# A change to a kernel

A Trainium2 kernel in raw Bass. Each change is traced through the code before it is run; then its result is given, and at the end why.

## The inputs

From the reference program:

~~~python
kernel_name = 'mk_hybrid_d1_jaxref_r8_06bdb6'
~~~

The reference program's inputs, by name, type and shape:

~~~text
L0_attn_a_x: float32 [4, 1024, 128]
L0_attn_a_Wq: float32 [128, 128]
L0_attn_a_Wk: float32 [128, 128]
L0_attn_a_Wv: float32 [128, 128]
L0_attn_a_Wo: float32 [128, 128]
L0_attn_a_bo: float32 [128]
L0_attn_a_planes_T: float32 [8, 32]
L0_attn_a_protos_T: float32 [4, 16]
L0_attn_a_logit_temp: float32 []
L0_attn_b_t_k: float32 [128, 128]
L0_attn_b_t_v: float32 [128, 128]
L0_attn_b_t_q: float32 [128, 128]
L0_attn_b_W1: float32 [32, 128]
L0_attn_b_b1: float32 [32]
L0_attn_b_W2: float32 [128, 32]
L0_attn_b_b2: float32 [128]
L0_ffn_router_weight: float32 [32, 128]
L0_ffn_router_bias: float32 [32]
L0_ffn_gate_w: float32 [32, 64, 128]
L0_ffn_up_w: float32 [32, 64, 128]
L0_ffn_down_w: float32 [32, 128, 64]
L0_ffn_shared_gate_w: float32 [128, 128]
L0_ffn_shared_up_w: float32 [128, 128]
L0_ffn_shared_down_w: float32 [128, 128]
~~~

## The kernel

This version passes the check below. Parts that the changes do not touch are left out, as marked.

~~~python
from contextlib import ExitStack
import numpy as np
import concourse.bass as bass
from concourse import mybir
F32 = mybir.dt.float32
F32R = mybir.dt.float32r
BF16 = mybir.dt.bfloat16
ALU = mybir.AluOpType
ACT = mybir.ActivationFunctionType
AX = mybir.AxisListType
ds = bass.ds
P = 128
NB = 4
NI = 8
GT = 4
GN = GT * P
NG = NB * NI // GT
HEADS, HD = 16, 8
TABLES, BITS, CORNERS = 8, 4, 16
NP = TABLES * BITS
S = TABLES * CORNERS
# ... lines 22 to 28 left out
LR = 1e-3
RH = 32
LOWEST = -3.0e38
SMALL = 30.0
class Chain:
    def __init__(self, eng, sem, per_turn=0, turn=0):
        self.eng, self.sem, self.base, self.n, self.per_turn = eng, sem, turn * per_turn, 0, per_turn
    def step(self, ins):
        self.n += 1
        ins.then_inc(self.sem, 1)
        self.eng.wait_ge(self.sem, self.base + self.n)
    def close(self):
        assert self.n == self.per_turn, (self.n, self.per_turn)
def apart(eng, tick):
    eng.sem_inc(tick, 1)
# ... lines 44 to 50 left out
def build(nc, A, out, stages=4):
    top = ExitStack()
    with top:
        def mk(ctx):
            return (lambda n, s, d: ctx.enter_context(nc.sbuf_tensor(n, s, d)),
                    lambda n: ctx.enter_context(nc.semaphore(n)))
        sb, sem = mk(top)
        PS = top.enter_context(nc.psum_tensor("PS", [P, 8, 512], F32))
        x = sb("x", [P, NB * NI + GT, P], F32)
        ident = sb("ident", [P, P], F32)
# ... lines 61 to 64 left out
        ticks = {n: sem(n) for n in ("tick", "tickp", "tickt")}
# ... lines 66 to 75 left out
def split_experts(nc, A, mk, raw, W, rbias, sel):
    ctx = ExitStack()
    with ctx:
        sb, sem = mk(ctx)
# ... lines 80 to 83 left out
        def _(sp):
            sp.dma_start(selF[:], A["sel"]).then_inc(s_w, 16)
            sp.dma_start(rbias[:], A["rbias"].partition_broadcast(P)).then_inc(s_w, 16)
        @block.scalar
        def _(a):
            for n in "gud":
                a.activation(W[n + "H"][:], raw[n][:], ACT.Copy).then_inc(s_h, 1)
# ... lines 91 to 98 left out
def attention(nc, A, mk, x, ident, PS, raw, rwH, rwL, ticks):
    ctx = ExitStack()
    with ctx:
        sb0, sem = mk(ctx)
        def sb(n, shape, d=F32):
            return sb0("a_" + n, shape, d)
# ... lines 105 to 112 left out
        half_neg, rstd, var_e = (sb(n, [P, GT]) for n in ("hn", "rstd", "vare"))
        xn = sb("xn", [P, GT, P])
# ... lines 115 to 140 left out
        s_x0, s_x, s_w, s_wc, s_m1, s_raw, s_rawd, s_temp = (
            sem("a_" + n) for n in ("x0", "x", "w", "wc", "m1", "raw", "rawd", "temp"))
# ... lines 143 to 146 left out
        TPB, PJ, BK, NV = (PS[:, n, :] for n in (0, 1, 6, 7))
# ... lines 148 to 151 left out
        def after(eng, name, value):
            if not isinstance(value, int) or value > 0:
                eng.wait_ge(s[name], value)
        def tokens(g):
            return x[:, ds(g * GT, GT), :].rearrange("p i f -> p (i f)")
        def spread(n, first, last, total=16):
# ... lines 158 to 160 left out
        OUT = 13
# ... lines 162 to 173 left out
        NW = 7
        WC = 1 + HC + 3 + 6 + 2 * 5
        @block.sync
        def _(sp):
            xi = A["x"].rearrange("b (p i) d -> p b i d", i=NI)
            sp.dma_start(x[:, 0:NI, :], xi[:, 0]).then_inc(s_x0, 16)
            sp.dma_start(ident[:], A["ident"]).then_inc(s_x0, 16)
            sp.dma_start(temp[:, 0:1], A["temp"].partition_broadcast(P)).then_inc(s_w, 16)
            sp.dma_start(msk[:], A["msk"]).then_inc(s_w, 16)
            sp.dma_start(bound[:, 0:BITS * CORNERS], A["protos"].rearrange("k r -> (k r)").unsqueeze(0)).then_inc(s_w, 16)
            sp.dma_start(wo[:], A["woT"]).then_inc(s_w, 16)
            sp.dma_start(bo[:], A["bo"].partition_broadcast(P)).then_inc(s_w, 16)
            for b in range(1, NB):
                sp.dma_start(x[:, b * NI:(b + 1) * NI, :], xi[:, b]).then_inc(s_x, 16)
            sp.dma_start(rw[:], A["rwT"]).then_inc(s_x, 16)
            for name in "udg":
                if name == "g":
                    sp.wait_ge(s_rawd, 1)
                sp.dma_start(raw[name][:], A["w_" + name]).then_inc(s_raw, 16)
            sp.wait_ge(s_raw, 48)
        def project_pool_rstd(g, G):
            after(g, "stat", G + 1)
            apart(g, s["tickp"])
            g.tensor_scalar(var_e[:], mv[:, :, 1], LN_EPS, None, ALU.add).then_inc(s["pc"], 1)
            g.wait_ge(s["pc"], G + 1)
            g.tensor_tensor(rstd[:], var_e[:], half_neg[:], ALU.pow).then_inc(s["rstd"], 1)
# ... lines 200 to 204 left out
        def _(g):
# ... lines 206 to 208 left out
            g.memset(x[:, NB * NI:, :], 0.0).then_inc(s_m1, 1)
# ... lines 210 to 212 left out
            g.wait_ge(s_w, 16 * NW)
            for c in range(NC):
                project_pool_low(g, 0, 0, c)
            def step(half, z, buckets, attends):
                G = 2 * half + z
                if attends:
                    x4 = x[:, ds((G - 2) * GT, GT), :]
                    g.tensor_tensor(x4, x4, bo[:].unsqueeze(1).to_broadcast([P, GT, P]), ALU.add).then_inc(s["xb"], 1)
                if not buckets:
                    return
                for n in range(16):
                    g.wait_ge(s["ri"], 16 * G + (n + 1))
                    after(g, "bk", 16 * G + (n - 3))
                    g.tensor_tensor(pn[:, n % 4, :].rearrange("p (q r) -> p q r", r=CORNERS),
                                    ee[:, n % 4, :].rearrange("p (q r) -> p q r", r=CORNERS),
                                    ri[:, n % 4, :].unsqueeze(2).to_broadcast([P, 32, CORNERS]),
                                    ALU.mult).then_inc(s["pn"], 1)
                    if n == 1:
                        project_pool_rstd(g, G + 1)
                    if 7 <= n < 11:
                        project_pool_low(g, G + 1, 1 - z, n - 7)
            pipeline(g, step)
        @block.scalar
        def _(a):
            a.dma_start(raws[:, 1024:], A["w_a"][:, 1024:]).then_inc(s_w, 16)
            a.dma_start(raws[:, 0:1024], A["w_a"][:, 0:1024]).then_inc(s_w, 16)
            def high_x(G, z):
                a.wait_ge(s["xt"], G + 1)
                a.activation(xH[:, z, :], PJ, ACT.Copy).then_inc(s["xh"], 1)
# ... lines 242 to 245 left out
            def keys(G, i):
                a.wait_ge(s["kp"], 4 * G + (i + 1))
                a.activation(kv[:, i, :, :], TPB.rearrange("p (h k) -> p h k", k=32), ACT.Copy).then_inc(s["kc"], 1)
            def high_q(G, c):
                a.wait_ge(s["qp"], 4 * G + (c + 1))
                after(a, "qs", 4 * G + c)
                a.activation(qH[:], PJ, ACT.Copy).then_inc(s["qh"], 1)
            def step(half, z, buckets, attends, guarded):
                G = 2 * half + z
                H = G - 2
                for n in range(16):
                    if attends and z == 0 and n == 0:
                        a.wait_ge(s["bk"], 16 * G)
                        a.activation(bT[:], BK, ACT.Copy).then_inc(s["bt"], 1)
                    if buckets:
                        if guarded:
                            a.wait_ge(s["d"], 16 * G + (n + 1))
                            src = dd[:, n % 2, :]
                        else:
                            a.wait_ge(s["lg"], 16 * G + (n + 1))
                            src = LG(n)
                        after(a, "pn", 16 * G + (n - 3))
                        a.activation(ee[:, n % 4, :], src, ACT.Exp).then_inc(s["e"], 1)
                    if buckets:
                        if n == 5:
                            high_x(G + 1, 1 - z)
                        if 7 <= n < 11:
                            planes(G + 1, 1 - z, n - 7)
                    if buckets and 1 <= n <= GT:
                        keys(G, n - 1)
                    if attends:
                        for m in spread(n, *A3):
                            a.wait_ge(s["ss"], 16 * H + (m + 1))
                            if m >= 8:
                                a.wait_ge(s["pv"], 4 * H + (m // 4 - 1))
                            a.activation(e2[:, m // 4 % 2, m % 4, :], SC(m), ACT.Exp, scale=float(HD) ** -0.5).then_inc(s["e2"], 1)
                            if m % 4 == 2 and m >= 6:
                                numerators(a, H, m // 4 - 1)
                        if n == A3[1]:
                            numerators(a, H, NC - 1)
                    if n < 4 and (attends and (buckets or z == 0) or z == 1 and buckets):
                        high_q(G - 1, n)
                if attends:
                    a.wait_ge(s["ht"], H + 1)
                    a.activation(oT[:], TPB, ACT.Copy).then_inc(s["oc"], 1)
            def numerators(a, H, c):
                a.wait_ge(s["pv"], 4 * H + (c + 1))
                a.activation(nT[:, c, :], NV, ACT.Copy).then_inc(s["nc"], 1)
            a.wait_ge(s_w, 16 * NW)
# ... lines 295 to 305 left out
        def _(v):
            def stats(G):
                for i in range(GT):
                    last = v.bn_stats(st[:, i, :], x[:, ds(G * GT + i, 1), :].rearrange("p o f -> p (o f)"))
                last.then_inc(s["st"], 1)
            def stats2(G):
# ... lines 312 to 315 left out
                last.then_inc(s["stat"], 1)
            def norm(G):
                v.wait_ge(s["rstd"], G + 1)
                for i in range(GT):
                    last = v.tensor_scalar(xn[:, i, :], x[:, ds(G * GT + i, 1), :].rearrange("p o f -> p (o f)"),
                                           mv[:, i, 0:1], rstd[:, i:i + 1], ALU.subtract, ALU.mult)
                last.then_inc(s["xn"], 1)
# ... lines 323 to 328 left out
            def stack_q(G, z, c):
                v.wait_ge(s["qh"], 4 * G + (c + 1))
                v.scalar_tensor_tensor(qs[:, z, c, :], qH[:].bitcast(F32), msk[:, 0:1], PJ,
                                       ALU.mult, ALU.add).then_inc(s["qs"], 1)
            def sums(G, n):
                v.wait_ge(s["e"], 16 * G + (n + 1))
                v.tensor_reduce(sm[:, n % 2, :], ee[:, n % 4, :].rearrange("p (q r) -> p q r", r=CORNERS),
                                AX.X, ALU.add).then_inc(s["sm"], 1)
# ... lines 337 to 339 left out
            def step(half, z, buckets, attends, guarded):
                G = 2 * half + z
                H = G - 2
                def outputs(i):
                    bank = (TPB, NV)[i % 2].rearrange("p (h k) -> p h k", k=32)
                    v.wait_ge(s["ot"], 4 * H + (i + 1))
                    v.reciprocal(rden[:, i, :], bank[:, :, HD]).then_inc(s["rd"], 1)
                    v.wait_ge(s["rd"], 4 * H + (i + 1))
                    v.tensor_tensor(on[:, i, :].rearrange("p (h d) -> p h d", d=HD), bank[:, :, 0:HD],
                                    rden[:, i, :].unsqueeze(2).to_broadcast([P, HEADS, HD]),
                                    ALU.mult).then_inc(s["on"], 1)
                for n in range(16):
                    if attends and z == 0 and n == 0:
                        stack_keys(half)
                    if buckets:
                        if guarded:
                            lg = LG(n).rearrange("p (q r) -> p q r", r=CORNERS)
                            v.wait_ge(s["lg"], 16 * G + (n + 1))
                            v.tensor_reduce(mx[:, n % 2, :], lg, AX.X, ALU.max).then_inc(s["mb"], 1)
# ... lines 359 to 374 left out
                    if attends:
# ... lines 376 to 387 left out
                        for m in spread(n, *A3):
                            if m % 4 == 0:
                                c = m // 4
                                v.wait_ge(s["nmt"], 4 * H + (c + 1))
                                v.tensor_tensor(qs[:, z, c, :], qs[:, z, c, :].bitcast(F32), TPB,
                                                ALU.add).then_inc(s["qf"], 1)
# ... lines 394 to 399 left out
                if attends:
# ... lines 401 to 403 left out
                    v.tensor_tensor(tokens(H), NV, tokens(H), ALU.add).then_inc(s["x"], 1)
            def stack_keys(half):
# ... lines 406 to 416 left out
                v.tensor_copy(bv[:, :, 0:HD],
                              TPB.rearrange("p (h k) -> p h k", k=32)[:, :, 24:32]).then_inc(s["bv"], 1)
# ... lines 419 to 426 left out
            v.wait_ge(s_w, 16 * NW)
# ... lines 428 to 432 left out
            b0, b1, b2, b3 = bound[:, 0:n], bound[:, n:2 * n], bound[:, 2 * n:2 * n + CORNERS], bound[:, 2 * n + CORNERS:]
# ... lines 434 to 439 left out
            v.sem_inc(s_temp, 1)
            v.wait_ge(s["rstd"], 1)
# ... lines 442 to 447 left out
            v.wait_ge(s_x, 16 * NB)
            split_rows(v, c, rwH[:], rwL[:], rw[:])
            v.sem_inc(s_rawd, 1)
            v.sem_inc(s["x"], 1)
# ... lines 452 to 459 left out
        def _(t):
            def transpose_x(G):
                t.wait_ge(s["xn"], G + 1)
                after(t, "qs", 4 * (G - 1))
                after(t, "af", 4 * G)
                apart(t, s["tickt"])
                for i in range(GT):
                    last = t.transpose(PJ[:, P * i:P * i + P], xn[:, i, :], ident[:])
                last.then_inc(s["xt"], 1)
# ... lines 469 to 475 left out
            def keys(G, z, i):
# ... lines 477 to 479 left out
                three_pass(t, TPB, (xH[:, z, tok], xL[:, z, tok]), (wkvH[:], wkvL[:])).then_inc(s["kp"], 1)
# ... lines 481 to 495 left out
            def step(half, z, buckets, attends):
                G = 2 * half + z
                H = G - 2
                def add(n):
# ... lines 500 to 516 left out
                def outputs(i):
                    bank = (TPB, NV)[i % 2]
# ... lines 519 to 587 left out
                if attends:
# ... lines 589 to 591 left out
                    last.then_inc(s["ht"], 1)
# ... lines 593 to 605 left out
            t.wait_ge(s_w, 16 * NW)
# ... lines 607 to 612 left out
def ffn(nc, A, mk, ticks, tag, x, ident, W, rwH, rwL, rbias, sel, PS, out=None, s_done=None):
    ctx = ExitStack()
    with ctx:
        sb0, sem = mk(ctx)
        def sb(n, shape, d):
            return sb0(tag + n, shape, d)
        identb = sb("identb", [P, P], BF16)
        st, mv = sb("st", [P, GT, 6], F32), sb("mv", [P, GT, 2], F32)
        half_neg, rstd, var_e = (sb(n, [P, GT], F32) for n in ("hn", "rstd", "vare"))
        xn = sb("xn", [P, GT, P], F32)
# ... lines 623 to 644 left out
        TPB, Y = PS[:, 0, :], PS[:, 7, :]
# ... lines 646 to 649 left out
        def bank(name, u, z):
# ... lines 651 to 653 left out
        def reuse(eng, name, k, u):
            if not isinstance(k, int) or k >= 3:
                eng.wait_ge(s[name], k - 2 + (u % NU < 2))
# ... lines 657 to 662 left out
        if out is not None:
            @block.sync
            def _(sp):
                o = out.rearrange("b (p i) d -> p b i d", i=NI)
                per = NI // GT
                for g in range(NG):
                    sp.wait_ge(s["iv"], g + 4)
                    tiles = slice(GT * (g % per), GT * (g % per) + GT)
                    sp.dma_start(o[:, g // per, tiles], x[:, g * GT:(g + 1) * GT, :]).then_inc(s_done, 16)
                sp.wait_ge(s_done, 16 * NG)
        @block.gpsimd
        def _(p):
            p.memset(half_neg[:], -0.5).then_inc(s["init"], 1)
            p.wait_ge(s["init"], 1)
            def prologue(g):
                p.wait_ge(s["stat"], g + 1)
                apart(p, s["tickp"])
                p.tensor_scalar(var_e[:], mv[:, :, 1], LN_EPS, None, ALU.add).then_inc(s["init"], 1)
                p.wait_ge(s["init"], g + 2)
                p.tensor_tensor(rstd[:], var_e[:], half_neg[:], ALU.pow).then_inc(s["rstd"], 1)
# ... lines 683 to 696 left out
        def _(a):
            def copy_x(g, z):
                a.wait_ge(s["xt"], g + 1)
                a.activation(xH[:, z, :], TPB, ACT.Copy).then_inc(s["xh"], 1)
# ... lines 701 to 703 left out
            def copy_w(g, z):
                a.wait_ge(s["wt"], g + 1)
                a.activation(wT[:, z, :], TPB[0:96, :].bitcast(BF16)[:, 0:GN], ACT.Copy).then_inc(s["wtc"], 1)
            def silu(g, u, z):
# ... lines 708 to 711 left out
                a.activation(sg[:, (u + z) % 2, :], bank("G", u, z), ACT.Silu).then_inc(s["sg"], 1)
            def high(g, u, z):
# ... lines 714 to 716 left out
                a.activation(bH[:, n, :], bt[:, n, :], ACT.Copy).then_inc(s["bh"], 1)
            def copy_y(g):
                a.wait_ge(s["dn"], g * NU + NU)
                a.activation(yT[:], Y, ACT.Copy).then_inc(s["yt"], 1)
# ... lines 721 to 743 left out
        def _(v):
# ... lines 745 to 748 left out
            PER = 27
            def parts(g, z):
                c = Chain(v, s["vc"], PER, g)
                xg = tokens(g)
                def stats():
                    for i in range(GT):
                        last = v.bn_stats(st[:, i, :], x[:, ds(g * GT + i, 1), :].rearrange("p o f -> p (o f)"))
                    c.step(last)
                    apart(v, s["tick"])
                    for i in range(GT):
                        last = v.bn_aggr(mv[:, i, :], st[:, i, :])
                    last.then_inc(s["stat"], 1)
                def norm():
                    v.wait_ge(s["rstd"], g + 1)
                    for i in range(GT):
                        last = v.tensor_scalar(xn[:, i, :], x[:, ds(g * GT + i, 1), :].rearrange("p o f -> p (o f)"),
                                               mv[:, i, 0:1], rstd[:, i:i + 1], ALU.subtract, ALU.mult)
                    last.then_inc(s["xn"], 1)
                def low_x():
                    v.wait_ge(s["xh"], g + 1)
                    v.tensor_tensor(xL[:, z, :], TPB, xH[:, z, :].bitcast(F32), ALU.subtract).then_inc(s["xl"], 1)
                def logits():
# ... lines 771 to 774 left out
                    v.tensor_tensor(lgs[:], near0[:], lg[:], ALU.add).then_inc(s["lgs"], 1)
# ... lines 776 to 805 left out
                def experts():
# ... lines 807 to 811 left out
                    c.step(v.tensor_scalar(cand[:, :, 0:EXPERTS], cand[:, :, 0:EXPERTS], 0.0, None, ALU.add))
                def best_experts():
                    apart(v, s["tick"])
# ... lines 815 to 818 left out
                def chosen():
                    apart(v, s["tick"])
# ... lines 821 to 823 left out
                def weights():
                    c.step(v.scalar_tensor_tensor(wgt[:], esel[:, :, 0:EXPERTS], -LOWEST, sc[:], ALU.is_equal,
                                                  ALU.mult))
                    c.step(v.tensor_reduce(den[:], wgt[:], AX.X, ALU.add))
                    c.step(v.tensor_scalar(den[:], den[:], 1e-20, None, ALU.add))
                    c.step(v.reciprocal(rden[:], den[:]))
                    c.step(v.scalar_tensor_tensor(w[:], rden[:].unsqueeze(2).to_broadcast([P, GT, EXPERTS]),
                                                  ROUTE_SCALE, wgt[:], ALU.mult, ALU.mult))
                def thirds():
# ... lines 833 to 837 left out
                    assert c.n == PER, c.n
                return [stats, norm, low_x, logits, recip, scores, best_first, best_second, groups, group_mask, experts,
                        best_experts, chosen, weights, thirds]
            def hidden(g, u, z):
# ... lines 842 to 849 left out
                v.tensor_tensor(bt[:, buf(u), :] if shared else at[:, n, :], sg[:, n, :], bank("U", u, z),
                                ALU.mult).then_inc(s["a"], 1)
            def add_y(g):
                v.wait_ge(s["yo"], g + 1)
                xg = tokens(g).rearrange("p i f -> p (i f)")
                v.tensor_tensor(xg, TPB, xg, ALU.add).then_inc(s["iv"], 1)
                v.wait_ge(s["iv"], g + 4)
            def weigh(g, u, z):
                k, n = g * NU + u, (u + z) % 2
                v.wait_ge(s["a"], k + 1)
                if u == UNITS:
                    v.wait_ge(s["b"], k)
                    v.sem_inc(s["b"], 1)
                else:
                    v.wait_ge(s["WB"], g * UNITS + (u + (u < UNITS)))
                    reuse(v, "bl", k, u)
                    v.tensor_tensor(bt[:, buf(u), :], at[:, n, :], bank("WB", u, z), ALU.mult).then_inc(s["b"], 1)
            def main(g, before, more, z):
                after = {}
                if more:
                    for u, part in zip(PART_AT, parts(g + 1, 1 - z)):
                        after.setdefault(u, []).append(part)
                for u in range(1, NU + more):
# ... lines 873 to 881 left out
                if not more:
# ... lines 883 to 888 left out
        def _(t):
            def transpose_x(g):
                t.wait_ge(s["xn"], g + 1)
                for i in range(GT):
                    last = t.transpose(TPB[:, P * i:P * i + P], xn[:, i, :], ident[:])
                last.then_inc(s["xt"], 1)
            def route(g, z):
                t.wait_ge(s["xl"], g + 1)
                for i in range(GT):
                    tok = slice(P * i, P * i + P)
                    last = three_pass(t, TPB[:, EXPERTS * i:EXPERTS * i + EXPERTS], (xH[:, z, tok], xL[:, z, tok]),
                                      (rwH[:], rwL[:]))
                last.then_inc(s["rt"], 1)
            def transpose_w(g):
                t.wait_ge(s["w3"], g + 1)
                apart(t, s["tickt"])
                for i in range(GT):
                    last = t.transpose(TPB[0:96, :].bitcast(BF16)[:, P * i:P * i + P], w3[:, i, :], identb[:])
                last.then_inc(s["wt"], 1)
            def products(g, u, z):
# ... lines 909 to 913 left out
                three_pass(t, bank("G", u, z), (W["gH"][:, n, :], W["gL"][:, n, :]), xs).then_inc(s["G"], 1)
                if later:
                    t.wait_ge(s["a"], k - 1)
                three_pass(t, bank("U", u, z), (W["uH"][:, n, :], W["uL"][:, n, :]), xs).then_inc(s["U"], 1)
            def weight(g, u, z):
# ... lines 919 to 925 left out
                t.matmul(bank("WB", u, z), sel[:, n, :], wT[:, zu, :], start=True, stop=True).then_inc(s["WB"], 1)
            def main(g, before, more, z):
                def down(u):
                    k, n, w = g * NU + u, buf(u % NU), u % NU
                    t.wait_ge(s["bl"], k + 1)
                    if u == 0 and before:
                        t.wait_ge(s["yt"], g)
                    last = three_pass(t, Y, (W["dH"][:, w, :], W["dL"][:, w, :]), (bH[:, n, :], bL[:, n, :]),
                                      start=(w == 0), stop=(w == UNITS))
                    last.then_inc(s["dn"], 1)
                for u in range(1, NU + more):
                    if more or u + 1 < NU:
                        products(g, u + 1, z)
                    weight(g, u - 1, z)
                    if more and u == NU:
                        transpose_w(g + 1)
                    if before or u >= LAG:
                        down(u - LAG)
                    if more and u == X_AT:
                        transpose_x(g + 1)
                    if more and u == ROUTE_AT:
                        route(g + 1, 1 - z)
                    if before and u == Y_AT:
                        if more:
                            t.wait_ge(s["lgs"], g + 2)
                        transpose_y(g - 1)
                if not more:
                    for u in range(NU - LAG, NU):
                        down(u)
                    transpose_y(g)
            def transpose_y(g):
                t.wait_ge(s["yt"], g + 1)
                for i in range(GT):
                    last = t.transpose(TPB[:, P * i:P * i + P], yT[:, P * i:P * i + P], ident[:])
                last.then_inc(s["yo"], 1)
            transpose_x(0)
            route(0, 0)
            t.wait_ge(s["iv"], 3)
            transpose_w(0)
            for u in range(2):
                products(0, u, 0)
            run_groups(t, main)
LAG = 4
X_AT, ROUTE_AT, Y_AT = 4, 6, 9
PART_AT = (1, 3, 5, 7, 7, 8, 9, 10, 12, 12, 13, 13, 14, 14, 15)
def recon(nc, A, mk, ticks, x, ident, PS):
    ctx = ExitStack()
    with ctx:
# ... lines 974 to 1079 stand in the diff
                v.tensor_tensor(vs[:], v0[:], rv[:], ALU.add).then_inc(s["vs"], 1)
# ... lines 1081 to 1186 stand in the diff
    from concourse import mybir as _mybir
    from concourse.bass_utils import run_bass_kernel_spmd as _run
    nc = _bacc.Bacc("TRN2", target_bir_lowering=False, num_devices=1)
    arrays = lay_out(inputs)
    args = {n: nc.dram_tensor("in_" + n, a.shape, _mybir.dt.from_np(a.dtype), kind="ExternalInput").ap()
            for n, a in arrays.items()}
    out = nc.dram_tensor("out_0", (NB, NI * P, P), _mybir.dt.float32, kind="ExternalOutput").ap()
    build(nc, args, out)
    r = _run(nc, [{"in_" + n: a for n, a in arrays.items()}], core_ids=[0])
    return r.results[0]["out_0"]
def lay_out(inputs):
    a, r, f = "L0_attn_a_", "L0_attn_b_", "L0_ffn_"
    c = np.ascontiguousarray
    def units(w, shared):
        return c(np.concatenate([w.reshape(UNITS, P, P), shared[None]]).transpose(2, 0, 1))
    I = {n: np.asarray(v) for n, v in inputs.items()}
    down = I[f + "down_w"].reshape(UNITS, 2, P, INNER).transpose(1, 3, 0, 2).reshape(P, UNITS, P)
    lo_q, lo_k = np.zeros((2, P), np.float32)
    for j in range(HC):
        lo_q[32 * j + 8:32 * j + 16] = -1
        lo_k[32 * j + 16:32 * j + 24] = -1
    sel = np.zeros((3, EXPERTS, UNITS, 2, INNER), np.float32)
    for e in range(EXPERTS):
        sel[:, e, e // 2, e % 2] = 1
    q, kk, v = (I[a + n].T.reshape(P, HEADS, HD) for n in ("Wq", "Wk", "Wv"))
    planes, protos = np.zeros((HEADS, HD, HEADS, NP), np.float32), np.zeros((HC * TABLES, BITS, HC * TABLES, CORNERS), np.float32)
    for h in range(HEADS):
        planes[h, :, h] = I[a + "planes_T"]
    for n in range(HC * TABLES):
        protos[n, :, n] = I[a + "protos_T"]
    w_a = np.concatenate([np.concatenate([q, q, q, np.zeros_like(q)], 2).reshape(P, 512),
                          np.concatenate([kk, kk, kk, v], 2).reshape(P, 512),
                          planes.reshape(P, 512), protos.reshape(P, 512), I[a + "Wk"]], 1)
    return {
        "x": c(I[a + "x"]),
        "w_a": w_a,
        "woT": c(I[a + "Wo"].T), "bo": c(I[a + "bo"]), "planes": c(I[a + "planes_T"]),
        "protos": c(I[a + "protos_T"]), "temp": c(I[a + "logit_temp"].reshape(1)),
        "rwT": c(I[f + "router_weight"].T), "rbias": c(I[f + "router_bias"]),
        "w_g": units(I[f + "gate_w"], I[f + "shared_gate_w"]),
        "w_u": units(I[f + "up_w"], I[f + "shared_up_w"]),
# ... lines 1228 to 1234 stand in the diff
~~~

## The check

Each version is built for the chip and then run in the instruction-level simulator with its race detector on. The run must end, and the outputs must be finite and agree with the reference within bounds. A version can fail by a data race, a semaphore race, a deadlock, NaN or inf, wrong values, a read of memory that it has not written, or a refusal by the build. The simulator fills memory that was never written with NaN and refuses most reads of bytes that still belong to an earlier tile. The race detector takes semaphore waits and drains, with what follows from them, as order. Queue order serves between TensorE's matmuls and transposes, except in the row-tile case below; on another engine it does not order a compute instruction's write after an earlier compute instruction's read, whatever the distance. It also counts as data races, when nothing orders them, two engines on one PSUM bank and 32-partition quadrant, reads included; two matmuls from different row tiles of one tiling mode into one bank and quadrant; and two Pool instructions in which different Q7 cores both read or both write the same 16 partitions, the cores being counted from each operand's start partition. A wait on an engine's compute instruction covers its earlier compute instructions. Most reads of SBUF or PSUM bytes last written under another tensor's name are refused, padding included.

## Change 1, to the kernel above

~~~diff
--- before.py
+++ after.py
@@ -974,106 +974,141 @@
         sb0, sem = mk(ctx)
         def sb(n, shape, d=F32):
             return sb0("r_" + n, shape, d)
+        NQ = P // RH
+        N4 = NI * P // NQ
+        QT = N4 // P
+        NGB = NI // GT
         tk, tv, tq, tkT, tvT, tqT, dn, dT = (sb(n, [P, P]) for n in "tk tv tq tkT tvT tqT dn dT".split())
         w1T = sb("w1T", [P, RH])
         w2e = sb("w2e", [P, RH + 1])
+        w2r = sb("w2r", [P, NQ, RH])
         w2eT = sb("w2eT", [RH + 1, P])
-        b1 = sb("b1", [RH, 1])
+        w2d = sb("w2d", [P, NQ, P])
+        b1 = sb("b1", [P, 1])
+        own = sb("own", [P, NQ])
+        rep = sb("rep", [P, P])
+        ones = sb("ones", [RH + 1, P])
         st, mv = sb("st", [P, NI, 6]), sb("mv", [P, NI, 2])
         half_neg, rstd, var_e = (sb(n, [P, NI]) for n in ("hn", "rstd", "vare"))
         xn = sb("xn", [P, NI, P])
         xT = sb("xT", [P, NI * P])
         par = sb("par", [P, 2 * RH])
-        hh = sb("hh", [RH + 1, RH])
+        cc = sb("cc", [P, 1])
+        hh = sb("hh", [P, NQ, RH])
         qpar = sb("qpar", [P, RH])
-        N2 = NI * P
-        v0, v1, vs, rv, cdf, ex, gp = (sb(n, [RH, N2]) for n in "v0 v1 vs rv cdf ex gp".split())
-        hd = sb("hd", [96, N2])
-        h2 = sb("h2", [RH + 1, N2])
+        v0, v1, vs, rv, cdf, ex, gp, h, dp, h2 = (sb(n, [P, N4]) for n in "v0 v1 vs rv cdf ex gp h dp h2".split())
+        db = sb("db", [P, 1])
         hdt = sb("hdt", [P, NI, 96])
-        M = sb("M", [P, 96])
+        M, Md = sb("M", [P, RH + 1]), sb("Md", [P, RH])
         gram = sb("gram", [RH + 1, RH + 1])
-        names = "w wc stat rstd xn xt xT par parc pre vs ge v1 ex dh dp hdt hdc m mc upd updc w2t w2c q qc pq h2 o x vc ac mem g1".split()
+        warm = sb("warm", [P, 1])
+        names = ("w wc stat rstd xn xt xT par parc hh pre v1 vs ge ex dh dp ht hc dt dc m mc md mdc up upc u1 u1c tw "
+                 "twc w2d q qc pq h2 o x vc g1").split()
         s = {n: sem("r_" + n) for n in names}
         s.update(ticks)
-        TPB, PRE, DH, HDT, MM, SM, OUT = (PS[:, n, :] for n in (0, 1, 2, 3, 4, 5, 7))
+        TPB, PRE, DH, HDT, MM, SM = (PS[:, n, :] for n in range(6))
+        OUT = (PS[:, 6, :], PS[:, 7, :])
         C = 2.0 / (NI * P * P)
         SQ = 0.3989422804014327
         block = ctx.enter_context(nc.Block())
-        NGB = NI // GT
+        def batches(eng, step):
+            with eng.Fori(0, NB - 1) as b:
+                step(b, True)
+            step(NB - 1, False)
         @block.sync
         def _(sp):
-            for dst, n in ((tk, "tk"), (tv, "tv"), (tq, "tq"), (tkT, "tkT"), (tvT, "tvT"), (tqT, "tqT"), (w1T, "w1T")):
+            for dst, n in ((tk, "tk"), (tv, "tv"), (tq, "tq"), (tkT, "tkT"), (tvT, "tvT"), (tqT, "tqT"), (w1T, "w1T"),
+                           (own, "own"), (rep, "rep"), (b1, "b1")):
                 sp.dma_start(dst[:], A[n]).then_inc(s["w"], 16)
             sp.dma_start(w2e[:, 0:RH], A["w2"]).then_inc(s["w"], 16)
             sp.dma_start(w2e[:, RH:RH + 1], A["b2"].unsqueeze(1)).then_inc(s["w"], 16)
-            sp.dma_start(b1[:], A["b1"].unsqueeze(1)).then_inc(s["w"], 16)
+        NW = 12
         @block.gpsimd
         def _(p):
-            p.memset(half_neg[:], -0.5)
-            p.memset(hd[0:64, :], 0.0).then_inc(s["mem"], 1)
-            p.wait_ge(s["mem"], 1)
-            p.memset(hd[32:33, :], 1.0)
-            p.memset(h2[32:33, :], 1.0).then_inc(s["mem"], 1)
-            p.wait_ge(s["mem"], 2)
-            with p.Fori(0, NB) as b:
+            def norm(b):
                 p.wait_ge(s["stat"], b + 1)
                 apart(p, s["tickp"])
                 p.tensor_scalar(var_e[:], mv[:, :, 1], LN_EPS, None, ALU.add).then_inc(s["g1"], 1)
-                p.wait_ge(s["g1"], b + 1)
+                p.wait_ge(s["g1"], b + 3)
                 p.tensor_tensor(rstd[:], var_e[:], half_neg[:], ALU.pow).then_inc(s["rstd"], 1)
+            p.memset(half_neg[:], -0.5)
+            p.memset(ones[:], 1.0)
+            p.memset(warm[:], 1.0)
+            p.memset(hdt[:], 0.0).then_inc(s["g1"], 1)
+            p.wait_ge(s["g1"], 1)
+            p.memset(hdt[:, :, RH:RH + 1], 1.0).then_inc(s["g1"], 1)
+            norm(0)
+            with p.Fori(1, NB) as b:
+                norm(b)
         @block.scalar
         def _(a):
-            def step(b):
+            def copy_x(b):
                 for k in range(NGB):
                     a.wait_ge(s["xt"], b * NGB + (k + 1))
                     a.activation(xT[:, GN * k:GN * k + GN], TPB, ACT.Copy).then_inc(s["xT"], 1)
+            def copy_w2():
+                a.activation(w2eT[:], TPB[0:RH + 1, 0:P], ACT.Copy).then_inc(s["twc"], 1)
+            def tiles(columns, bank):
+                return (hdt[:].rearrange("p (j q) c -> p q j c", q=QT)[:, :, :, columns],
+                        bank.rearrange("p (q j r) -> p q j r", q=QT, r=RH))
+            def step(b, more):
                 a.wait_ge(s["par"], b + 1)
-                a.activation(par[:], SM[:, 0:2 * RH], ACT.Copy).then_inc(s["ac"], 1)
-                a.activation(hh[:], SM[0:RH + 1, 2 * RH:3 * RH], ACT.Copy).then_inc(s["parc"], 1)
+                a.activation(par[:], SM[:, 0:2 * RH], ACT.Copy)
+                a.activation(cc[:], SM[:, 192:193], ACT.Copy).then_inc(s["parc"], 1)
                 a.wait_ge(s["vs"], b + 1)
-                a.activation(hd[0:RH, :], vs[:], ACT.Gelu).then_inc(s["ge"], 1)
+                a.activation(h[:], vs[:], ACT.Gelu).then_inc(s["ge"], 1)
                 a.activation(ex[:], v1[:], ACT.Exp, scale=-0.5).then_inc(s["ex"], 1)
-                for k in range(NGB):
-                    a.wait_ge(s["hdt"], b * NGB + (k + 1))
-                    a.activation(hdt[:, GT * k:GT * k + GT, :], HDT[:, 0:GT * 96].rearrange("p (i c) -> p i c", i=GT),
-                                 ACT.Copy).then_inc(s["hdc"], 1)
+                a.activation(warm[:], warm[:], ACT.Gelu)
+                a.wait_ge(s["ht"], b + 1)
+                a.activation(*tiles(slice(0, RH), HDT[:, 0:QT * P]), ACT.Copy).then_inc(s["hc"], 1)
                 a.wait_ge(s["m"], b + 1)
-                a.activation(M[:], MM[:, 0:96], ACT.Copy).then_inc(s["ac"], 1)
-                a.activation(gram[:], SM[0:RH + 1, 96:96 + RH + 1], ACT.Copy).then_inc(s["mc"], 1)
-                a.wait_ge(s["w2t"], b + 2)
-                a.activation(w2eT[:], DH[0:RH + 1, 0:P], ACT.Copy).then_inc(s["w2c"], 1)
+                a.activation(M[:], MM[:, 0:RH + 1], ACT.Copy)
+                a.activation(gram[:], SM[0:RH + 1, 200:200 + RH + 1], ACT.Copy).then_inc(s["mc"], 1)
+                a.wait_ge(s["dt"], b + 1)
+                a.activation(*tiles(slice(64, 64 + RH), HDT[:, QT * P:2 * QT * P]), ACT.Copy).then_inc(s["dc"], 1)
+                a.wait_ge(s["md"], b + 1)
+                a.activation(Md[:], MM[:, 64:64 + RH], ACT.Copy).then_inc(s["mdc"], 1)
+                a.wait_ge(s["tw"], b + 2)
+                copy_w2()
                 a.wait_ge(s["q"], b + 1)
-                a.activation(qpar[:], SM[:, 160:160 + RH], ACT.Copy).then_inc(s["qc"], 1)
-                for k in range(NGB):
-                    a.wait_ge(s["pq"], b * NGB + (k + 1))
-                    a.activation(h2[0:RH, GN * k:GN * k + GN], (PRE if k == 0 else DH)[0:RH, :], ACT.Gelu,
-                                 bias=b1[:, 0:1]).then_inc(s["h2"], 1)
-            a.wait_ge(s["w2t"], 1)
-            a.activation(w2eT[:], DH[0:RH + 1, 0:P], ACT.Copy).then_inc(s["w2c"], 1)
-            a.wait_ge(s["w2c"], 1)
-            with a.Fori(0, NB) as b:
-                step(b)
+                a.activation(qpar[:], SM[:, 240:240 + RH], ACT.Copy).then_inc(s["qc"], 1)
+                a.wait_ge(s["pq"], b + 1)
+                a.wait_ge(s["u1c"], b + 1)
+                a.activation(h2[:], PRE[:, 0:N4], ACT.Gelu, bias=b1[:, 0:1]).then_inc(s["h2"], 1)
+                if more:
+                    copy_x(b + 1)
+            copy_x(0)
+            a.wait_ge(s["tw"], 1)
+            copy_w2()
+            batches(a, step)
         @block.vector
         def _(v):
-            PER = 1 + 2 + 1 + 2 + 2 + 3
-            def step(b):
-                c = Chain(v, s["vc"], PER, b)
+            PER = 6
+            def stats(b):
                 for i in range(NI):
                     last = v.bn_stats(st[:, i, :], x[:, ds(b * NI + i, 1), :].rearrange("p o f -> p (o f)"))
-                c.step(last)
+                last.then_inc(s["wc"], 1)
+                v.wait_ge(s["wc"], b + 2)
                 apart(v, s["tick"])
                 for i in range(NI):
                     last = v.bn_aggr(mv[:, i, :], st[:, i, :])
                 last.then_inc(s["stat"], 1)
+            def norm(b):
                 v.wait_ge(s["rstd"], b + 1)
                 for i in range(NI):
                     last = v.tensor_scalar(xn[:, i, :], x[:, ds(b * NI + i, 1), :].rearrange("p o f -> p (o f)"),
                                            mv[:, i, 0:1], rstd[:, i:i + 1], ALU.subtract, ALU.mult)
                 last.then_inc(s["xn"], 1)
+            def own_w2():
+                v.tensor_tensor(w2d[:], TPB[:, P:2 * P].unsqueeze(1).to_broadcast([P, NQ, P]),
+                                own[:].unsqueeze(2).to_broadcast([P, NQ, P]), ALU.mult).then_inc(s["w2d"], 1)
+            def step(b, more):
+                c = Chain(v, s["vc"], PER, b)
+                v.wait_ge(s["par"], b + 1)
+                v.tensor_tensor(hh[:], SM[:, 2 * RH:2 * RH + P].rearrange("p (j r) -> p j r", r=RH),
+                                own[:].unsqueeze(2).to_broadcast([P, NQ, RH]), ALU.mult).then_inc(s["hh"], 1)
                 v.wait_ge(s["pre"], b + 1)
-                for k, bank in enumerate((PRE, DH)):
-                    c.step(v.tensor_scalar(v0[:, GN * k:GN * k + GN], bank[0:RH, :], b1[:, 0:1], None, ALU.add))
+                c.step(v.tensor_scalar(v0[:], PRE[:, 0:N4], b1[:, 0:1], None, ALU.add))
                 v.tensor_tensor(v1[:], v0[:], v0[:], ALU.mult).then_inc(s["v1"], 1)
                 v.wait_ge(s["v1"], b + 1)
                 c.step(v.tensor_scalar(rv[:], v1[:], 1e-24, 4e-12, ALU.is_lt, ALU.mult))
@@ -1081,106 +1116,134 @@
                 v.wait_ge(s["vs"], b + 1)
                 c.step(v.reciprocal(rv[:], vs[:]))
                 v.wait_ge(s["ge"], b + 1)
-                c.step(v.tensor_tensor(cdf[:], hd[0:RH, :], rv[:], ALU.mult))
+                c.step(v.tensor_tensor(cdf[:], h[:], rv[:], ALU.mult))
                 v.wait_ge(s["ex"], b + 1)
                 c.step(v.scalar_tensor_tensor(gp[:], v0[:], SQ, ex[:], ALU.mult, ALU.mult))
                 c.step(v.tensor_tensor(gp[:], gp[:], cdf[:], ALU.add))
+                v.wait_ge(s["parc"], b + 1)
                 v.wait_ge(s["dh"], b + 1)
-                for k, bank in enumerate((PRE, DH)):
-                    last = v.scalar_tensor_tensor(hd[64:96, GN * k:GN * k + GN], bank[0:RH, :], C,
-                                                  gp[:, GN * k:GN * k + GN], ALU.mult, ALU.mult)
-                last.then_inc(s["dp"], 1)
-                v.wait_ge(s["upd"], b + 1)
-                c.step(v.scalar_tensor_tensor(w2e[:], MM[:, 96:96 + RH + 1], -LR * C, w2e[:], ALU.mult, ALU.add))
-                c.step(v.scalar_tensor_tensor(w1T[:], MM[:, 160:160 + RH], -LR, w1T[:], ALU.mult, ALU.add))
-                c.step(v.scalar_tensor_tensor(b1[:], MM[0:RH, 200:201], -LR, b1[:], ALU.mult, ALU.add))
-                v.sem_inc(s["updc"], 1)
-                for k in range(NGB):
-                    v.wait_ge(s["o"], b * NGB + (k + 1))
-                    xg = x[:, ds(b * NI + GT * k, GT), :].rearrange("p i f -> p (i f)")
-                    v.tensor_tensor(xg, OUT if k == 0 else TPB, xg, ALU.add).then_inc(s["x"], 1)
-                v.wait_ge(s["x"], b * NGB + NGB)
+                v.scalar_tensor_tensor(dp[:], DH[:, 0:N4], cc[:, 0:1], gp[:], ALU.add, ALU.mult).then_inc(s["dp"], 1)
+                v.wait_ge(s["dp"], 2 * b + 1)
+                v.tensor_reduce(db[:], dp[:], AX.X, ALU.add).then_inc(s["dp"], 1)
+                v.wait_ge(s["up"], b + 1)
+                v.scalar_tensor_tensor(w2e[:], MM[:, 128:128 + RH + 1], -LR * C, w2e[:], ALU.mult,
+                                       ALU.add).then_inc(s["upc"], 1)
+                v.wait_ge(s["upc"], 2 * b + 2)
+                v.tensor_copy(w2r[:], w2e[:, 0:RH].unsqueeze(1).to_broadcast([P, NQ, RH])).then_inc(s["upc"], 1)
+                if more:
+                    stats(b + 1)
+                v.wait_ge(s["u1"], b + 1)
+                v.scalar_tensor_tensor(w1T[:], MM[:, 192:192 + RH], -LR * C, w1T[:], ALU.mult, ALU.add)
+                v.scalar_tensor_tensor(b1[:], MM[:, 240:241], -LR * C, b1[:], ALU.mult, ALU.add).then_inc(s["u1c"], 1)
+                v.wait_ge(s["tw"], b + 2)
+                own_w2()
+                if more:
+                    norm(b + 1)
+                for q in range(QT):
+                    v.wait_ge(s["o"], b * QT + (q + 1))
+                    xq = x[:, ds(b * NI, NI), :].rearrange("p (j q) f -> p q j f", q=QT)[:, q]
+                    v.tensor_tensor(xq, OUT[q].rearrange("p (j f) -> p j f", f=P), xq, ALU.add).then_inc(s["x"], 1)
                 c.close()
-            v.wait_ge(s["w"], 160)
+            v.wait_ge(s["w"], 16 * NW)
             v.tensor_tensor(dn[:], tk[:], tv[:], ALU.subtract)
+            v.tensor_copy(w2r[:], w2e[:, 0:RH].unsqueeze(1).to_broadcast([P, NQ, RH])).then_inc(s["upc"], 1)
             v.tensor_tensor(dT[:], tkT[:], tvT[:], ALU.subtract).then_inc(s["wc"], 1)
-            with v.Fori(0, NB) as b:
-                step(b)
+            stats(0)
+            norm(0)
+            batches(v, step)
         @block.tensor
         def _(t):
-            def turn_w2(n):
-                t.transpose(DH[0:RH + 1, 0:P], w2e[:], ident[:]).then_inc(s["w2t"], 1)
-            def step(b):
+            def transpose_x(b):
                 t.wait_ge(s["xn"], b + 1)
                 for k in range(NGB):
                     if k:
                         t.wait_ge(s["xT"], b * NGB + k)
+                    apart(t, s["tickt"])
                     for i in range(GT):
                         last = t.transpose(TPB[:, P * i:P * i + P], xn[:, GT * k + i, :], ident[:])
                     last.then_inc(s["xt"], 1)
+            def turn_w2():
+                t.transpose(TPB[0:RH + 1, 0:P], w2e[:], ident[:])
+                t.transpose(TPB[:, P:2 * P], w2r[:].rearrange("p j r -> p (j r)"), ident[:]).then_inc(s["tw"], 1)
+            def blocks(bank, weights, stop=True):
+                for j in range(NQ):
+                    last = t.matmul(bank[RH * j:RH * j + RH, 0:N4], weights, xT[:, N4 * j:N4 * j + N4],
+                                    start=True, stop=stop, skip_group_check=True)
+                return last
+            def step(b, more):
+                w2 = w2r[:].rearrange("p j r -> p (j r)")
                 t.matmul(SM[:, 0:RH], tk[:], w1T[:], start=True, stop=True)
                 t.matmul(SM[:, RH:2 * RH], dn[:], w2e[:, 0:RH], start=True, stop=True)
-                t.matmul(SM[0:RH + 1, 2 * RH:3 * RH], w2e[:], w2e[:, 0:RH], start=True, stop=True).then_inc(s["par"], 1)
+                t.matmul(SM[:, 2 * RH:2 * RH + P], w2, w2, start=True, stop=True)
+                t.matmul(SM[:, 192:193], w2, w2e[:, RH:RH + 1], start=True, stop=True).then_inc(s["par"], 1)
                 t.wait_ge(s["parc"], b + 1)
                 t.wait_ge(s["xT"], b * NGB + NGB)
-                for k, bank in enumerate((PRE, DH)):
-                    last = t.matmul(bank[0:RH, :], par[:, 0:RH], xT[:, GN * k:GN * k + GN], start=True, stop=True)
-                last.then_inc(s["pre"], 1)
-                t.wait_ge(s["vs"], b + 1)
+                blocks(PRE, par[:, 0:RH]).then_inc(s["pre"], 1)
+                blocks(DH, par[:, RH:2 * RH], stop=False)
+                for q in range(QT):
+                    for j in range(NQ):
+                        i = QT * j + q
+                        t.matmul(OUT[q][:, P * j:P * j + P], xT[:, P * i:P * i + P], tqT[:], start=(j == 0), stop=False,
+                                 skip_group_check=True)
+                t.wait_ge(s["hh"], b + 1)
                 t.wait_ge(s["ge"], b + 1)
-                for k, bank in enumerate((PRE, DH)):
-                    t.matmul(bank[0:RH, :], par[:, RH:2 * RH], xT[:, GN * k:GN * k + GN], start=True, stop=False)
-                    last = t.matmul(bank[0:RH, :], hh[:], hd[0:RH + 1, GN * k:GN * k + GN], start=False, stop=True)
-                last.then_inc(s["dh"], 1)
-                t.wait_ge(s["dp"], b + 1)
-                for k in range(NGB):
-                    if k:
-                        t.wait_ge(s["hdc"], b * NGB + k)
-                    apart(t, s["tickt"])
-                    for i in range(GT):
-                        n = GT * k + i
-                        last = t.transpose(HDT[:, 96 * i:96 * i + 96], hd[:, P * n:P * n + P], ident[0:96, 0:96])
-                    last.then_inc(s["hdt"], 1)
-                t.wait_ge(s["hdc"], b * NGB + NGB)
+                t.matmul(DH[:, 0:N4], hh[:].rearrange("p j r -> p (j r)"), h[:], start=False, stop=True,
+                         skip_group_check=True).then_inc(s["dh"], 1)
+                for q in range(QT):
+                    last = t.transpose(HDT[:, P * q:P * q + P], h[:, P * q:P * q + P], ident[:])
+                last.then_inc(s["ht"], 1)
+                t.wait_ge(s["hc"], b + 1)
                 for i in range(NI):
-                    t.matmul(MM[:, 0:96], xn[:, i, :], hdt[:, i, :], start=(i == 0), stop=(i == NI - 1))
+                    t.matmul(MM[:, 0:RH + 1], xn[:, i, :], hdt[:, i, 0:RH + 1], start=(i == 0), stop=(i == NI - 1))
                 for i in range(NI):
-                    last = t.matmul(SM[0:RH + 1, 96:96 + RH + 1], hdt[:, i, 0:RH + 1], hdt[:, i, 0:RH + 1],
+                    last = t.matmul(SM[0:RH + 1, 200:200 + RH + 1], hdt[:, i, 0:RH + 1], hdt[:, i, 0:RH + 1],
                                     start=(i == 0), stop=(i == NI - 1))
                 last.then_inc(s["m"], 1)
                 t.wait_ge(s["mc"], b + 1)
-                t.matmul(MM[:, 96:96 + RH + 1], dT[:], M[:, 0:RH + 1], start=True, stop=False)
-                t.matmul(MM[:, 96:96 + RH + 1], w2eT[:], gram[:], start=False, stop=True)
-                t.matmul(MM[:, 160:160 + RH], tkT[:], M[:, 64:96], start=True, stop=True)
+                t.wait_ge(s["twc"], b + 1)
+                t.matmul(MM[:, 128:128 + RH + 1], dT[:], M[:], start=True, stop=False)
+                t.matmul(MM[:, 128:128 + RH + 1], w2eT[:], gram[:], start=False, stop=True).then_inc(s["up"], 1)
+                t.wait_ge(s["dp"], 2 * b + 1)
+                apart(t, s["tickt"])
+                for q in range(QT):
+                    last = t.transpose(HDT[:, P * (QT + q):P * (QT + q) + P], dp[:, P * q:P * q + P], ident[:])
+                last.then_inc(s["dt"], 1)
+                t.wait_ge(s["upc"], 2 * b + 3)
+                t.wait_ge(s["dc"], b + 1)
                 for i in range(NI):
-                    last = t.matmul(MM[0:RH, 200:201], hdt[:, i, 64:96], hdt[:, i, RH:RH + 1],
-                                    start=(i == 0), stop=(i == NI - 1))
-                last.then_inc(s["upd"], 1)
-                t.wait_ge(s["updc"], b + 1)
+                    last = t.matmul(MM[:, 64:64 + RH], xn[:, i, :], hdt[:, i, 64:64 + RH], start=(i == 0),
+                                    stop=(i == NI - 1))
+                last.then_inc(s["md"], 1)
+                t.wait_ge(s["mdc"], b + 1)
+                t.wait_ge(s["dp"], 2 * b + 2)
+                t.matmul(MM[:, 192:192 + RH], tkT[:], Md[:], start=True, stop=True)
+                t.matmul(MM[:, 240:241], rep[:], db[:], start=True, stop=True).then_inc(s["u1"], 1)
+                t.wait_ge(s["upc"], 2 * b + 3)
                 apart(t, s["tickt"])
-                turn_w2(b)
-                t.matmul(SM[:, 160:160 + RH], tq[:], w1T[:], start=True, stop=True).then_inc(s["q"], 1)
+                turn_w2()
+                t.wait_ge(s["u1c"], b + 1)
+                t.matmul(SM[:, 240:240 + RH], tq[:], w1T[:], start=True, stop=True).then_inc(s["q"], 1)
+                t.wait_ge(s["twc"], b + 2)
+                for q in range(QT):
+                    t.matmul(OUT[q], ones[RH:RH + 1, :], w2eT[RH:RH + 1, :].unsqueeze(1).to_broadcast([1, NQ, P]),
+                             start=False, stop=False, skip_group_check=True)
                 t.wait_ge(s["qc"], b + 1)
-                t.wait_ge(s["w2c"], b + 2)
-                for k, bank in enumerate((PRE, DH)):
-                    t.matmul(bank[0:RH, :], qpar[:], xT[:, GN * k:GN * k + GN], start=True, stop=True)\
-                        .then_inc(s["pq"], 1)
-                for k in range(NGB):
-                    t.wait_ge(s["h2"], b * NGB + (k + 1))
-                    for i in range(GT):
-                        n = GT * k + i
-                        o = (OUT if k == 0 else TPB)[:, P * i:P * i + P]
-                        t.matmul(o, xT[:, P * n:P * n + P], tqT[:], start=True, stop=False)
-                        last = t.matmul(o, h2[:, P * n:P * n + P], w2eT[:], start=False, stop=True)
-                    last.then_inc(s["o"], 1)
-                t.wait_ge(s["x"], b * NGB + NGB)
-            t.wait_ge(s["w"], 160)
-            t.wait_ge(s["mem"], 2)
-            turn_w2(-1)
-            t.wait_ge(s["wc"], 1)
-            t.wait_ge(s["w2c"], 1)
-            with t.Fori(0, NB) as b:
-                step(b)
+                blocks(PRE, qpar[:]).then_inc(s["pq"], 1)
+                t.wait_ge(s["w2d"], b + 1)
+                t.wait_ge(s["h2"], b + 1)
+                for q in range(QT):
+                    t.matmul(OUT[q], h2[:, P * q:P * q + P], w2d[:].rearrange("p j f -> p (j f)"), start=False,
+                             stop=True, skip_group_check=True).then_inc(s["o"], 1)
+                if more:
+                    transpose_x(b + 1)
+                t.wait_ge(s["x"], b * QT + QT)
+            transpose_x(0)
+            t.wait_ge(s["xT"], NGB)
+            t.wait_ge(s["upc"], 1)
+            t.wait_ge(s["g1"], 2)
+            turn_w2()
+            t.wait_ge(s["twc"], 1)
+            batches(t, step)
 def kernel(**inputs):
     import numpy as _np
     import concourse.bacc as _bacc
@@ -1228,7 +1291,8 @@
         "w_d": c(np.concatenate([down, I[f + "shared_down_w"].T[:, None]], axis=1)),
         "tk": c(I[r + "t_k"]), "tv": c(I[r + "t_v"]), "tq": c(I[r + "t_q"]), "tkT": c(I[r + "t_k"].T),
         "tvT": c(I[r + "t_v"].T), "tqT": c(I[r + "t_q"].T), "w1T": c(I[r + "W1"].T), "w2": c(I[r + "W2"]),
-        "b1": c(I[r + "b1"]), "b2": c(I[r + "b2"]),
+        "b1": c(np.tile(I[r + "b1"], P // RH)[:, None]), "b2": c(I[r + "b2"]),
         "ident": np.eye(P, dtype=np.float32), "msk": c(np.stack([lo_q, lo_k], axis=1)),
         "sel": sel.reshape(96, UNITS, P),
+        "own": np.repeat(np.eye(P // RH, dtype=np.float32), RH, 0), "rep": np.tile(np.eye(RH, dtype=np.float32), (P // RH, P // RH)),
     }
~~~

### Trace

**Step 1. Inventory, in diff order.**
- Buffers: NQ=4, N4=256, QT=2. New w2r, w2d, own, rep, ones, cc, Md, db, warm. hh becomes [128,4,32]; v0 through h2 become [128,256]. hd is gone.
- PSUM: TPB=0, PRE=1, DH=2, HDT=3, MM=4, SM=5, OUT=banks 6 and 7.
- Sync: 10+2 DMAs, NW=12.
- Pool: memsets of half_neg, ones, warm, hdt; g1 counts moved to b+3.
- ACT: copy_x moved to the tail, copy_w2 from TPB; par, cc, gram, qpar from SM; M, Md from MM.
- DVE: hh read from SM, own_w2 read from TPB, reductions, three updates, x added from OUT.
- TensorE: column-blocked products, OUT opened early, turn_w2 into TPB.
- Host: tiled b1, own, rep.

**Step 2. Load count and Pool counts.** The loop has 7+3=10 DMAs and w2e adds 2, so `v.wait_ge(s["w"], 16 * NW)` waits for 192, which is every load. TensorE no longer waits on w itself. Its prelude has `t.wait_ge(s["upc"], 1)`, raised by DVE after that wait, so the loaded operands are ordered. g1 is 1 after the hdt memset, 2 after the ones column, and 3 in norm(0) against a wait of b+3=3; at b=3 it is 6 against 6. Counts agree.

**Step 3. Is each new buffer written before it is read?** hdt columns 0:32 come from ACT (hc), 32 from Pool, 64:96 from ACT (dc). w2eT is 33 rows, with row 32 equal to b2. ones row 32 comes from Pool, and TensorE waits g1>=2. warm is memset before g1=1, and ACT reaches it through stat, rstd, xn, xt. own, rep and b1 are loaded. Nothing is read unwritten.

**Step 4. Do the blocked products compute the old quantities?** `blocks` puts tokens 256j..256j+255 in partitions 32j..32j+31, so tile i=2j+q sits at columns 128q, the index used for OUT. own[p,j] is 1 for p//32==j, so hh is block diagonal in W2ᵀW2. cc supplies W2ᵀb2, formerly the ones row. The factor C moves from dp to `-LR * C` in w1T and b1. rep sums db over the four copies. The arithmetic holds.

**Step 5. Written bits in OUT.** For each q, j=0 has start=True and M=128, clearing bank 6 or 7 in four quadrants; j=1..3 find clear bits and overwrite, as the Trainium skill's PSUM page describes. The b2 matmul and the h2 matmul then add on set bits. The b2 matmul has K=1 at row 32, another row tile. Its `twc` wait (b+2) follows ACT's copy after turn_w2's tw, which covers the earlier OUT products; the later h2 wait follows pq, issued after the b2 matmul. Both directions are ordered by waits, not only by the queue. Whether the builder takes a [1,4,128] moving operand against a [128,512] output is not shown.

**Step 6. Bank 5 after `par`.** TensorE ends its four SM matmuls with `.then_inc(s["par"], 1)`. ACT then does `a.wait_ge(s["par"], b + 1)` and reads `SM[:, 0:2 * RH]` and `SM[:, 192:193]`. DVE does `v.wait_ge(s["par"], b + 1)` and reads `SM[:, 2 * RH:2 * RH + P]` for hh. At b=0 both waits want 1 and are met by the same increment. Both engines read bank 5 on all four quadrants, in disjoint columns.

Does another wait order them? DVE's preceding wait is for its prelude or last batch's `o`. Its later `parc` wait stands after the hh instruction, far down at the dp step. ACT's next wait is `vs`, also after its SM reads. hh is raised for TensorE alone, which waits `hh` after `parc`. So neither read waits for the other. The Trainium skill's PSUM page says reads against reads collide too when two engines use one bank and quadrant, whichever columns they touch, and the check counts this as a data race. The finding stands at b=0 and repeats at every b.

**Step 7. Bank 0 after `tw`.** turn_w2 writes TPB[0:33,0:128] and TPB[:,128:256] and raises tw once. ACT: `a.wait_ge(s["tw"], b + 2)` then `copy_w2()` reads TPB[0:33,0:128], quadrants 0 and 1. DVE: `v.wait_ge(s["tw"], b + 2)` then `own_w2()` reads TPB[:,128:256], all quadrants. At b=0 both wait for 2. DVE never waits `twc` and ACT never waits `w2d`; only TensorE waits for both. This is a second unordered pair on bank 0, quadrants 0 and 1. The prelude's copy_w2 has no DVE partner, so it is free of this.

**Step 8. MM and HDT.** ACT reads MM[:,0:33], raises mc, and TensorE then raises up before DVE reads MM[:,128:161]. TensorE waits upc 2b+3 (3 at b=0: prelude 1, then 2 and 3) before writing MM[:,64:96]. ACT's Md copy raises mdc before u1, then DVE reads. The chain alternates correctly. HDT is read only by ACT; the dt transposes follow the mc wait, which covers hc.

**Step 9. DH and PRE.** TensorE writes DH while DVE may read PRE; these are different banks. DVE reads DH after dh. The qpar product rewrites PRE after u1c, past DVE's v0 read. ACT reads PRE after pq.

**Step 10. Could it hang first?** At b=0 TensorE needs parc, xT=2, hh and ge, each available from ACT or DVE with no reverse need. DVE's stats(1) raises stat, Pool raises rstd, and norm(1) follows own_w2. ACT's copy_x(1) waits xt, raised by transpose_x(1), which needs only xn=2 and ACT's xT. TensorE waits x last, and DVE's adds wait o, raised earlier. At b=3 `more` is false on all three, and Pool's loop ends at norm(3). wc runs 1, then b+2 against the waits. vc takes six c.step calls: v0 and rv, the unprinted vs section aside, then reciprocal, cdf, gp, gp, which printed lines make 6. No cycle appears.

**Step 11. Weighing.** The arithmetic, counts and has_written use hold. Two ACT/DVE read pairs share a PSUM bank and quadrant with only a common producer: SM after par, met first in batch 0, then TPB after tw. The missing order exists on every schedule, so the detector should report it. The broadcast moving operand is a smaller risk of refusal. The forecast is a data race on bank 5 between ACT's par and cc copies and DVE's hh product.

Verdict before the run: it fails with a data race (chance of passing: 5 in 100).

### Result

The version failed with a data race.

~~~text
PsumBankConflict: PSUM bank conflict (core 0): Activation READ(PS) and the earlier DVE READ(PS) both use PSUM bank 5, partitions 0-31, and nothing orders them: the earlier instruction is DVE instruction #1620 and engine Activation is only synchronized with DVE instructions through #1619.
Prior Instruction I-9633 : DVE TensorTensor wait:S[r_par]>=R[DVE_tmp_9630] out=[dt.float32@r_hh_set:[[128, 128], [1, 128]]] in=[dt.float32@PS_set+2624:[[4096, 128], [1, 128]], dt.float32@r_own_set:[[4, 128], [1, 4], [0, 32]]] op=AluOpType.mult  update:S[r_hh]++1
Current Instruction I-9533 : ACT Activation wait:S[r_par]>=R[Activation_tmp_9530] out=[dt.float32@r_par_set:[[64, 128], [1, 64]]] in=[dt.float32@PS_set+2560:[[4096, 128], [1, 64]], 0, 1, 0] func=ActivationFunctionType.Copy 
  Fi
~~~

## Trying a fix

Step 6 found this fault: DVE I-9633 is the hh product at bank 5 column 64, offset 2624, and ACT I-9533 is the par copy at 2560. ACT is ordered only through DVE #1619, not #1620. Step 7's bank 0 pair has the same slip, so the fix lets DVE follow ACT in both.

~~~diff
--- before.py
+++ after.py
@@ -1105,5 +1105,5 @@
             def step(b, more):
                 c = Chain(v, s["vc"], PER, b)
-                v.wait_ge(s["par"], b + 1)
+                v.wait_ge(s["parc"], b + 1)
                 v.tensor_tensor(hh[:], SM[:, 2 * RH:2 * RH + P].rearrange("p (j r) -> p j r", r=RH),
                                 own[:].unsqueeze(2).to_broadcast([P, NQ, RH]), ALU.mult).then_inc(s["hh"], 1)
@@ -1136,5 +1136,5 @@
                 v.scalar_tensor_tensor(w1T[:], MM[:, 192:192 + RH], -LR * C, w1T[:], ALU.mult, ALU.add)
                 v.scalar_tensor_tensor(b1[:], MM[:, 240:241], -LR * C, b1[:], ALU.mult, ALU.add).then_inc(s["u1c"], 1)
-                v.wait_ge(s["tw"], b + 2)
+                v.wait_ge(s["twc"], b + 2)
                 own_w2()
                 if more:
~~~

`parc` comes after both SM copies and `twc` after the TPB copy, so each DVE read follows ACT's, and TensorE's writes by way of ACT. The counts match: `parc` is b+1, and `twc` is 1 from the prelude plus b+1. ACT reaches both copies without `hh` or `w2d`, so no cycle forms. TensorE already waits for `hh` and `w2d` before rewriting the banks. The risk left is a hidden value error or another race. Chance of passing: 82 in 100.

The patched version passed the check.

The pass confirms that the two changed waits together satisfy the check; the patched version was not run on a chip. It does not prove the bank 0 hunk, which was not tested alone and whose pair no message named. The patch cures the fault with real order and gives up the overlap of ACT's copies with DVE's reads in both banks. The later `v.wait_ge(s["parc"], b + 1)` still stands and is now redundant.

One reason given before the run is wrong for the second copy. ACT reaches `copy_w2()` only after its wait for `ht`, and TensorE raises `ht` after its own wait for `hh`, so that copy does need `hh` of the same batch. There is still no cycle: `hh` needs only `parc`, which ACT raises before that, and `twc` does not need `w2d` of the same batch.

## Why change 1 failed

The deciding rule is the check's, and the Trainium skill's PSUM page states it too: two engines on one bank and quadrant conflict, reads included, whatever the columns. Before the change ACT alone read bank 5 after `par`, copying hh itself.

A chip would be harmed if the reads overlap: the page measured ScalarE-read with VectorE-read raising `PSUM_COLLISION`, mostly with wrong data for the readers.

The trace in hindsight. Step 6 decided it and names the reported pair. Step 7's bank 0 pair is a real fault by the printed code, though no run names it; the patched version orders it with `twc`.

Step 10 has one false phrase: "the unprinted vs section". The line `v.tensor_tensor(vs[:], v0[:], rv[:], ALU.add).then_inc(s["vs"], 1)` is printed and is no `c.step`; the count of 6 (v0, rv, reciprocal, cdf, gp, gp) holds.

The pass of the patched version settles, for the build and the simulator, step 5's doubt about the broadcast moving operand, since that matmul is unchanged there, and agrees with step 10's finding of no cycle.

To carry over. When one producer's semaphore releases two engines that read the same PSUM bank and 32-partition quadrant, check that waits order one read after the other, directly or by way of another engine, even where both only read and their columns are disjoint.
